# A change to a kernel

A Trainium2 kernel in raw Bass. Each change is traced through the code before it is run; then its result is given, and at the end why.

## The inputs

The reference program's inputs, by name, type and shape:

~~~text
x: float32 [64, 64, 256]
cond_8: float32 [64, 8]
L0_cond_W_base: float32 [256, 256]
L0_cond_b_base: float32 [256]
L0_cond_As: float32 [8, 16, 256]
L0_cond_Bs: float32 [8, 256, 16]
L0_ffn_gate_w: float32 [8, 256]
L0_ffn_w_gate: float32 [8, 256, 352]
L0_ffn_w_up: float32 [8, 256, 352]
L0_ffn_w_down: float32 [8, 352, 256]
L0_ffn_sw_gate: float32 [256, 704]
L0_ffn_sw_up: float32 [256, 704]
L0_ffn_sw_down: float32 [704, 256]
~~~

## The kernel

This version passes the check below. Parts that the changes do not touch are left out, as marked.

~~~python
from contextlib import ExitStack
import concourse.bass as bass
from concourse import mybir
F32 = mybir.dt.float32
F32R = mybir.dt.float32r
BF16 = mybir.dt.bfloat16
F16 = mybir.dt.float16
U16 = mybir.dt.uint16
I32 = mybir.dt.int32
ALU = mybir.AluOpType
ACT = mybir.ActivationFunctionType
AX = mybir.AxisListType
P = 128
TOPK = 2
LORA_SCALING = 2.0
ROUTED_SCALE = 2.5
def adaln_moe(nc, x, cond, w_base, b_base, lora_a, lora_b, gate_w, w_gate, w_up, w_down,
              sw_gate, sw_up, sw_down, out):
    NB, SEQ, D = x.shape
    E, RANK, _ = lora_a.shape
    F = w_gate.shape[2]
    FS = sw_gate.shape[1]
    T = NB * SEQ
    NT = T // P
# ... lines 25 to 27 left out
    FULL = F // P
    REST = F - FULL * P
    FC = FULL + 1
    NBLK = (TOPK * T + E * (P - 1)) // P
    NBLKP = NBLK + NBLK % 2
    GT = 512
    TG = GT // P
    NG = T // GT
# ... lines 36 to 38 left out
    NC = SFULL + 1
    SW = 2 * FS
    NPG = 5
    NPRE = NPG * NC
    UE = NPRE
    UP = NPRE + NBLK
    TURN = 12
    WARM = 14
# ... lines 47 to 60 stand in the diff
        def sem(name):
            return ctx.enter_context(nc.semaphore(name))
        bank = [ctx.enter_context(nc.psum_tensor(f"bank{i}", [P, 512], F32)) for i in range(8)]
        ident = sb("ident", [P, P])
# ... lines 65 to 70 stand in the diff
        with ExitStack() as own:
            sg_own = sb("sg_own", [P, K, SW], F32, own)
            sd_own = sb("sd_own", [P, NC, D], F32, own)
        sg_l = sb("sg_l", [P, K, SW], F32R)
        sd_l = sb("sd_l", [P, NC, D], F32R)
        xs_h = [sb("xs_h1", [P, K, GT], F32R)]
        with ExitStack() as own:
            xs_w = [sb("xs_w1", [P, K, GT], F32, own)]
        xs_l = [sb("xs_l1", [P, K, GT], F32R)]
        raw = sb("raw", [P, 2 * K, GT], U16)
        with ExitStack() as proj:
            xt_h = [sb(f"xt_h{i}", [P, K, GT], F32R, proj) for i in range(2)]
            xt_l = [sb(f"xt_l{i}", [P, K, GT], F32R, proj) for i in range(2)]
            x1_half = [sb(f"x1_half{i}", [P, TG, 2 * D], U16, proj) for i in range(2)]
        gt_h = [sb(f"gt_h{i}", [P, GT], F32R) for i in range(2)]
        gt_l = [sb(f"gt_l{i}", [P, GT], F32R) for i in range(2)]
# ... lines 87 to 102 stand in the diff
        with ExitStack() as own:
            rt_w = [sb(f"rt_w{i}", [P, D], F32, own) for i in range(2)]
        rt_l = [sb(f"rt_l{i}", [P, D], F32R) for i in range(2)]
        y_sb = sb("y_sb", [P, TG, D])
        GU, DN = K * 2 * F, FC * D
        REC = GU + DN
        HI, LO = 0, E * REC
        PAD = NT // 2
        R3 = [P, NT, E]
        def inside(what, at, shapes):
            with ExitStack() as own:
                sb(f"pad_{what}", [P, at], F32, own)
                return [sb(name, shape, dt, own) for name, shape, dt in shapes]
        w_own = inside("own", LO, [(f"w_own{e}", [P, REC], F32) for e in range(E)])
        xin0, xin1, x1_0, x1_1 = inside("a", HI + 4 * REC, [
            (f"{n}{i}", [P, TG, d], F32) for n, d in (("xin", D), ("x1_", DX)) for i in range(2)])
# ... lines 119 to 124 left out
        assert 2 * TG * (D + DX) + 32 <= 2 * REC
        assert 2 * GT + 2 * K * (ER + DX) + 3 * DX + NB + 96 <= 2 * REC
# ... lines 127 to 130 left out
        tri, ones, step128, upto, iota_pad, iota_blk, down_e, mark, upto0, upto1, pos = inside("d", LO + 6 * REC, [
            ("tri", [P, P], BF16), ("ones", [P, P], BF16), ("step128", [P, NT], F32), ("upto", [P, E, E], F32),
            ("iota_pad", [P, PADS], F32), ("iota_blk", [P, NBLKP], F32), ("down_e", [P, E], F32),
            ("mark", [P, PAD + NT + 1, E], BF16), ("upto_tile0", [P, PAD + NT, E], BF16),
            ("upto_tile1", [P, PAD + NT, E], BF16), ("pos", R3, F32)])
        upto_tile = [upto0, upto1]
        assert 2 * K * GT <= REC
        assert NT * E + 2 * P + NT + E * E + NBLKP + E + (PAD + NT + 1) * E * 3 // 2 + 112 <= REC
# ... lines 139 to 141 left out
        prob, prob2, tmp, hot0, hot1 = inside("f", HI + 7 * REC, [
            ("prob", R3, F32), ("prob2", R3, F32), ("tmp", R3, BF16), ("hot0", R3, BF16), ("hot1", R3, BF16)])
        hot = [hot0, hot1]
        red, ee, bend, bbase, tokens_to, pad_cmp, pads_f, slot_f, blk_cmp, blk_ef = inside("g", LO + 7 * REC, [
            ("red", [P, NT], F32), ("ee", [P, E, E], F32), ("bend", [P, E], F32), ("bbase", [P, E], F32),
            ("tokens_to", [P, E], F32), ("pad_cmp", [P, PADS, E], F32), ("pads_f", [P, PADS], F32),
            ("slot_f", [P, TOPK, NT], F32), ("blk_cmp", [1, NBLKP, E], BF16), ("blk_ef", [1, NBLKP], F32)])
        with ExitStack() as own:
            raw_p = sb("raw_p", [P, 2 * K, GT], U16, own)
            xs_h.append(sb("xs_h2", [P, K, GT], F32R, own))
            with ExitStack() as whole:
                xs_w.append(sb("xs_w2", [P, K, GT], F32, whole))
            xs_l.append(sb("xs_l2", [P, K, GT], F32R, own))
            acc = [sb(f"acc{j}", [P, TG, D], F32, own) for j in range(NG)]
            pick = [[sb(f"pick{c}_{j}", [P, TG, D], F32, own) for j in range(NG)] for c in range(TOPK)]
        assert K * GT * 3 + NG * 3 * TG * D <= 2 * E * REC
        w_all = sb("w_all", [P, 2, E, REC], F32R)
        s_ident, s_const = sem("s_ident"), sem("s_const")
        s_dg, s_da, s_dw, s_db, s_dc, s_dbias, s_dcond = (sem(f"s_d{n}") for n in ("g", "a", "w", "b", "c", "bias", "cond"))
        s_gT, s_aT, s_cT, s_fold = sem("s_gT"), sem("s_aT"), sem("s_cT"), sem("s_fold")
        s_cond, s_gate, s_ath, s_atl, s_wer = (sem(f"s_{n}") for n in ("cond", "gate", "ath", "atl", "wer"))
        s_wah, s_wal, s_bh, s_bl, s_bg = (sem(f"s_{n}") for n in ("wah", "wal", "bh", "bl", "bg"))
        s_xin = [sem(f"s_xin{i}") for i in range(2)]
        s_tx, s_txh, s_txl = sem("s_tx"), sem("s_txh"), sem("s_txl")
        s_H, s_hw, s_hwh, s_hwl = sem("s_H"), sem("s_hw"), sem("s_hwh"), sem("s_hwl")
        s_p, s_x1, s_half = sem("s_p"), sem("s_x1"), sem("s_half")
        s_x1st = [sem(f"s_x1st{i}") for i in range(2)]
        s_sraw = [sem(f"s_sraw{i}") for i in range(K + 1)]
        s_shi, s_slo = sem("s_shi"), sem("s_slo")
        s_wraw = [sem(f"s_wraw{n}") for n in range(E)]
        s_whi, s_wlo = sem("s_whi"), sem("s_wlo")
        s_pool = sem("s_pool")
        s_raw, s_word, s_xsh, s_xsl = sem("s_raw"), sem("s_word"), sem("s_xsh"), sem("s_xsl")
        s_G, s_U, s_act, s_g, s_gh, s_gl = (sem(f"s_{n}") for n in ("G", "U", "act", "mul", "gh", "gl"))
        s_D, s_first, s_fin = sem("s_D"), sem("s_first"), sem("s_fin")
        s_res, s_base = sem("s_res"), sem("s_base")
# ... lines 178 to 186 stand in the diff
        s_y = sem("s_y")
        s_sc = [sem(f"s_sc{i}") for i in range(4)]
        s_acc = [sem(f"s_acc{j}") for j in range(NG)]
        s_mix, s_emix, s_out = sem("s_mix"), sem("s_emix"), sem("s_out")
        block = ctx.enter_context(nc.Block())
        TX, MAIN, HB = bank[0:2], [bank[2], bank[3], bank[4], bank[6]], bank[5]
        G_B, U_B, Y_B = [bank[0], bank[2]], [bank[1], bank[3]], bank[4:6]
        RANK_B = bank[6]
        NB_AT = (NT + 1) * E
        PC_AT = NB_AT + E
        IOTA_AT = PC_AT + E
        assert IOTA_AT + NBLKP <= 512
# ... lines 199 to 203 left out
        def n_up(u):
            if u < NPRE:
# ... lines 206 to 223 left out
        def routed_part(e, i):
            lo, rows_of = ((0, P), (2 * F, P), (GU, P), (GU + FULL * D, REST))[i]
            hi = (2 * F, 4 * F, GU + FULL * D, REC)[i]
            return (w_own[e][0:rows_of, lo:hi], w_all[0:rows_of, 0, e, lo:hi], w_all[0:rows_of, 1, e, lo:hi])
# ... lines 228 to 236 stand in the diff
                if i >= 2:
                    sp.wait_ge(s_tx, 2 * (i - 1))
                sp.dma_start(xin[i % 2][:], x_rows[i * GT:(i + 1) * GT, :].rearrange("(t p) d -> p t d", p=P)
                             ).then_inc(s_xin[i % 2], 16)
# ... lines 241 to 251 left out
            def load_expert(e):
                for w, c in ((w_gate, 0), (w_up, F)):
                    sp.dma_start(w_own[e][:, 0:GU].rearrange("p (k f) -> p k f", k=K)[:, :, c:c + F],
# ... lines 255 to 258 left out
                sp.dma_start(dn[0:REST, FULL, :], w_down[e][FULL * P:F, :]).then_inc(s_wraw[e], 16)
            def store_x1(i):
                sp.wait_ge(s_half, 2 * (i + 1))
                sp.dma_start(x1_dram[i * GT:(i + 1) * GT, :].rearrange("(t p) d -> p t d", p=P), x1_half[i % 2][:]
                             ).then_inc(s_x1st[i % 2], 16)
            def load_raw(j, to):
                sp.wait_ge(s_x1st[j % 2], 16 * (j // 2 + 1))
# ... lines 266 to 277 stand in the diff
                sp.dma_start_transpose(turned[i % 4][:], slot_dram[i * P:(i + 1) * P, 0:2 * D]).then_inc(s_turn[i % 4], 16)
            load_x(0)
            sp.dma_start(base_raw[:], w_base.rearrange("(k p) c -> p k c", p=P)).then_inc(s_dw, 16)
            sp.dma_start(g_raw[:], gate_w).then_inc(s_dg, 16)
            sp.dma_start(b_row[:], b_base.rearrange("(k p) -> k p", p=P)).then_inc(s_dc, 16)
            sp.dma_start(bias[:, 0:D], b_base.rearrange("(a o) -> a o", a=1).broadcast_to([P, D])).then_inc(s_dbias, 16)
# ... lines 284 to 286 left out
            for i in range(NG):
                if i + 3 < NG:
# ... lines 289 to 295 left out
                if i == 3:
                    load_raw(0, raw)
                if i == NG - 1:
                    load_raw(1, raw)
                store_x1(i)
            def load_res(j):
                if j >= 1:
                    sp.wait_ge(s_base, 16 * j)
                sp.dma_start(y_sb[:], x_rows[j * GT:(j + 1) * GT, :].rearrange("(t p) d -> p t d", p=P)).then_inc(s_res, 16)
            def store_base(j):
                sp.wait_ge(s_fin, 2 * (j + 1))
                sp.dma_start(base_dram[j * GT:(j + 1) * GT, :].rearrange("(t p) d -> p t d", p=P), y_sb[:]).then_inc(s_base, 16)
            load_expert(2)
            sp.wait_ge(s_exp_in, NG)
# ... lines 310 to 346 stand in the diff
                sp.dma_start(acc[j][:], start[j * GT:(j + 1) * GT, :].rearrange("(t p) d -> p t d", p=P)).then_inc(s_acc[j], 16)
                for c in range(TOPK):
                    r = c * T + j * GT
                    sp.dma_start(pick[c][j][:], y_dram[r:r + GT, :].rearrange("(t p) d -> p t d", p=P)).then_inc(s_acc[j], 16)
# ... lines 351 to 356 left out
            def store_early(j):
                sp.wait_ge(s_emix, TOPK * TG * (j + 1))
# ... lines 359 to 361 left out
            load_raw(NPG + 1, raw_p)
            for i in range(4):
                sp.wait_ge(s_sc[i], 16 * ((NBLK - i + 3) // 4))
# ... lines 365 to 368 left out
            load_raw(NPG + 2, raw_p)
# ... lines 370 to 380 left out
            last = NG - 1
            for n, (first, end) in ((0, (0, 2)), (2, (3, 4))):
                sp.wait_ge(s_fin, 2 * last + n + 1)
                r = last * GT
                sp.dma_start(out_rows[r + first * P:r + end * P, :].rearrange("(t p) d -> p t d", p=P),
                             acc[last][:, first:end, :]).then_inc(s_out, 16)
            sp.wait_ge(s_out, 16 * (2 * (NG - NPG) + 1 + NPG))
        @block.gpsimd
        def _(pool):
            n_pool = [0]
            def link(ins):
                n_pool[0] += 1
                ins.then_inc(s_pool, 1)
                pool.wait_ge(s_pool, n_pool[0])
            def before_dma():
                pool.wait_ge(s_pool, n_pool[0])
                n_pool[0] += 1
                pool.tensor_tensor(spare[0:1, 1:2], spare[0:1, 0:1], spare[0:1, 0:1], ALU.add).then_inc(s_pool, 1)
            pool.memset(spare[:], 0.0)
            link(pool.memset(ident[:], 1.0))
            pool.affine_select(out=ident[:], in_=ident[:], compare_op=ALU.is_equal, fill=0.0, base=0,
                               pattern=[[-1, P]], channel_multiplier=1).then_inc(s_ident, 1)
            small = dict(allow_small_or_imprecise_dtypes=True)
# ... lines 404 to 409 stand in the diff
            link(pool.affine_select(out=tri[:], in_=tri[:], compare_op=ALU.is_gt, fill=0.0, base=0,
                                    pattern=[[1, P]], channel_multiplier=-1))
            link(pool.memset(upto[:], 1.0))
            link(pool.affine_select(out=upto[:], in_=upto[:], compare_op=ALU.is_ge, fill=0.0, base=0,
                                    pattern=[[1, E], [-1, E]], channel_multiplier=0))
# ... lines 415 to 417 left out
            pool.memset(mark[:, PAD + NT, :], 0.0).then_inc(s_const, 1)
# ... lines 419 to 423 left out
            def routed_low(e):
                for i in range(N_PART):
                    own_ap, hi, lo = routed_part(e, i)
                    pool.wait_ge(s_whi, TURN_OF[e] * N_PART + i + 1)
                    pool.tensor_tensor(lo, own_ap, hi.bitcast(F32), ALU.subtract).then_inc(s_wlo, 1)
            def split_low(j):
                b = xs_of(j)
                for k in range(K):
# ... lines 432 to 457 stand in the diff
            while d < NT:
                dst = upto_tile[step % 2]
                link(pool.tensor_tensor(dst[:, PAD:PAD + NT, :], src[:, PAD:PAD + NT, :],
                                        src[:, PAD - d:PAD + NT - d, :], ALU.add))
# ... lines 462 to 484 stand in the diff
                scatter(i)
            for j in range(NPG + 1, NG):
                split_low(j)
        @block.tensor
        def _(pe):
            def turn_x(i):
# ... lines 491 to 493 left out
                for k in range(K):
                    for t in range(TG):
# ... lines 496 to 507 left out
            def main(i, t):
                if i >= 1:
                    pe.wait_ge(s_x1, TG * (i - 1) + t + 1)
# ... lines 511 to 554 left out
            for o in range(K):
                mm = pe.matmul(bank[6][:, 4 * E:5 * E], gate_t[:, K * E + o:K * E + o + 1].broadcast_to([P, P]),
                               gate_t[:, o * E:(o + 1) * E], start=(o == 0), stop=(o == K - 1))
            mm.then_inc(s_fold, 1)
            for i in range(NG):
# ... lines 560 to 566 left out
                else:
                    for t in range(3):
                        main(i, t)
                    if i + 1 < NG:
# ... lines 571 to 582 left out
            def gate(j, c):
# ... lines 584 to 590 left out
                elif u == 1:
                    pe.wait_ge(s_x1, NT)
                elif u < NPRE or u > UP + 1:
# ... lines 594 to 598 left out
            def up(j, c):
                u = unit(j, c)
                if c < SFULL:
                    if 2 <= u < NPRE or u > UP + 1:
                        pe.wait_ge(s_gl, u - 1)
                    into(U_B[c % 2], j, SFULL + c, s_U)
            def down(j, c):
# ... lines 606 to 609 left out
                for t in range(TG):
                    if (j, c, t) == (NG - 1, NC - 1, 2):
# ... lines 612 to 623 left out
            def rank():
                pe.wait_ge(s_const, 1)
                pe.wait_ge(s_sums, 1)
                W = (NT + 1) * E
                sums = upto_tile[(NT.bit_length() - 2) % 2]
# ... lines 629 to 632 left out
            order = [(j, c) for j in range(NG) for c in range(NC)]
            for u, (j, c) in enumerate(order[:NPRE]):
# ... lines 635 to 640 left out
            down(*order[NPRE - 2])
            pe.wait_ge(s_wlo, N_PART * E)
            pe.wait_ge(s_blk, 1)
            def expert_of(b):
                _, es = nc.values_load_multi_w_load_instructions(
                    blk_e[0:1, bass.ds(b, 1)], engines=[mybir.EngineType.PE], min_val=0, max_val=E - 1,
# ... lines 647 to 654 left out
            def e_gate_up(i, par, e, following):
                pe.wait_ge(s_rtl, i + 1)
                e_next = e
                for to, c, ready in ((EG, 0, s_G), (EU, F, s_U)):
                    for k in range(K):
                        wh, wl = (w_all[:, h, bass.ds(e, 1), k * 2 * F + c:k * 2 * F + c + F]
                                  .rearrange("p e f -> p (e f)") for h in range(2))
                        mm = three_pass(pe, to[:, 0:F], rt_h[par][:, k * P:(k + 1) * P], rt_l[par][:, k * P:(k + 1) * P],
# ... lines 663 to 667 left out
            def e_down(i, par, e):
# ... lines 669 to 671 left out
                for c in range(FC):
                    n = P if c < FULL else REST
                    cols = slice(c * P, (c + 1) * P)
                    both = w_all[0:n, :, bass.ds(e, 1), GU + c * D:GU + (c + 1) * D].rearrange("p h e d -> p h (e d)")
                    high = w_all[0:n, 0, bass.ds(e, 1), GU + c * D:GU + (c + 1) * D].rearrange("p e d -> p (e d)")
# ... lines 677 to 688 left out
            down(*order[NPRE - 1])
            e_step(1, 1, before, expert, None)
            n_turns = (NBLK - 3) // TURN
# ... lines 692 to 699 left out
            for n in range(i, NBLK):
                before, expert = expert, e_step(n, n % 2, before, expert, None if n + 1 == NBLK else n + 1)
            e_turn_g(NBLK - 1)
            for v, (j, c) in enumerate(order[NPRE:]):
                gate(j, c)
                if v >= 2:
                    down(*order[NPRE + v - 2])
                if v == 0:
                    e_down(NBLK - 1, (NBLK - 1) % 2, before)
# ... lines 709 to 712 left out
        def _(sc):
# ... lines 714 to 726 left out
            def hw_high(i):
                sc.wait_ge(s_hw, i + 1)
                if i >= 1:
                    sc.wait_ge(s_p, TG * i)
# ... lines 731 to 740 left out
            def halves(i, h):
                sc.wait_ge(s_x1, TG * (i + 1))
                if i >= 2:
                    sc.wait_ge(s_x1st[i % 2], 16 * (i // 2))
                words = x1[i % 2][:].bitcast(U16).rearrange("p t (d h) -> p t d h", h=2)
                sc.copy(x1_half[i % 2][:, :, h * D:(h + 1) * D], words[:, :, 0:D, h]).then_inc(s_half, 1)
            def word(j, k, h):
# ... lines 748 to 751 left out
                words = xs_w[b][:, k, :].bitcast(U16).rearrange("p (t h) -> p t h", h=2)
                sc.copy(words[:, :, h], (raw if j <= NPG else raw_p)[:, 2 * h + k, :]).then_inc(s_word, 1)
# ... lines 754 to 774 left out
            def router_exp(i):
                sc.wait_ge(s_exp_in, i + 1)
                rows_of = slice(i * TG, (i + 1) * TG)
                sc.activation(prob[:, rows_of, :], pos[:, rows_of, :], ACT.Exp).then_inc(s_exp, 1)
            for i in range(NG):
# ... lines 780 to 785 left out
                if i + 1 < NG:
# ... lines 787 to 797 left out
            router_exp(NG - 1)
# ... lines 799 to 814 left out
            def r_word_high(i):
                sc.wait_ge(s_turn[i % 4], 16 * (i // 4 + 1))
                if i >= 2:
                    sc.wait_ge(s_U, n_up(UE + i - 2))
                words = rt_w[i % 2][:].bitcast(U16).rearrange("p (k s h) -> p k s h", k=K, h=2)
                sc.copy(words[:, :, :, 1], turned[i % 4][:, K:2 * K, :]).then_inc(s_rhi, 1)
            def r_high(i):
                sc.wait_ge(s_rlo, i + 1)
                sc.wait_ge(s_rhi, i + 1)
                sc.copy(rt_h[i % 2][:], rt_w[i % 2][:]).then_inc(s_rth, 1)
# ... lines 825 to 827 left out
            def e_silu(i):
                sc.wait_ge(s_G, UE + i + 1)
                sc.wait_ge(s_g, UE + i)
                sc.activation(act[:, 0:F], EG[:, 0:F], ACT.Silu).then_inc(s_act, 1)
            silu(0, 0)
            halves(NG - 1, 0)
            g_high(0, 0)
            halves(NG - 1, 1)
# ... lines 836 to 839 left out
            for u in range(1, NPRE):
                j, c = divmod(u, NC)
                silu(j, c)
                g_high(j, c)
                if c in (1, 2) and j + 1 < NPG:
                    split(j + 1, c - 1)
                if u in high_at:
# ... lines 847 to 858 stand in the diff
                e_high(i - 1)
                if i + 1 < NBLK:
                    r_high(i + 1)
                if 8 <= i < 14:
# ... lines 863 to 868 left out
            e_high(NBLK - 1)
            for u in range(UP, UP + (NG - NPG) * NC):
# ... lines 871 to 873 left out
                if c in (1, 2) and j + 1 < NG:
                    split(j + 1, c - 1)
            sc.wait_ge(s_fin, 2 * (NG - 1) + 2)
            sc.dma_start(out_rows[T - 2 * P:T - P, :], acc[NG - 1][:, 2, :]).then_inc(s_out, 16)
        @block.vector
        def _(v):
            v.wait_ge(s_dcond, 16)
            v.tensor_scalar(cond_er[:].rearrange("b (e r) -> b e r", e=E),
                            cond_in[:].rearrange("b (e r) -> b e r", r=1).broadcast_to([NB, E, RANK]),
                            LORA_SCALING, None, ALU.mult).then_inc(s_cond, 1)
# ... lines 884 to 890 left out
            def lora_weigh(i):
# ... lines 892 to 894 left out
                w = w_er[:, i * GB:(i + 1) * GB].rearrange("p (b o) -> p b o", o=1).broadcast_to([P, GB, SEQ])
                v.tensor_tensor(HB[:, 0:GT].rearrange("p (b o) -> p b o", b=GB),
                                HB[:, 0:GT].rearrange("p (b o) -> p b o", b=GB), w, ALU.mult).then_inc(s_hw, 1)
# ... lines 898 to 900 left out
            def add_bias(i, t):
                v.wait_ge(s_p, TG * i + t + 1)
# ... lines 903 to 908 left out
                v.tensor_tensor(x1[i % 2][:, t, :], MAIN[t][:, 0:DX], bias[:], ALU.add).then_inc(s_x1, 1)
# ... lines 910 to 916 left out
            def link(ins, cost=2):
                count[0] += 1
                ins.then_inc(s_r, 1)
                v.wait_ge(s_r, count[0])
                return cost
            def small(ins):
                return link(ins, cost=1)
            def logits_less_max(i):
                of, rows_of = x1[i % 2][:, :, D:DX], slice(i * TG, (i + 1) * TG)
                v.wait_ge(s_x1, TG * (i + 1))
                link(v.tensor_reduce(red[:, rows_of], of, AX.X, ALU.max))
                v.tensor_tensor(pos[:, rows_of, :], of, red[:, rows_of].rearrange("p (t o) -> p t o", o=1)
                                .broadcast_to([P, TG, E]), ALU.subtract).then_inc(s_exp_in, 1)
            for i in range(NG):
# ... lines 931 to 938 left out
                if i + 1 < NG:
                    x_low(i + 1, 0)
                add_bias(i, 1)
                if i + 1 < NG:
# ... lines 943 to 945 left out
            logits_less_max(NG - 1)
            def over_e(a):
                return a[:].rearrange("p (t o) -> p t o", o=1).broadcast_to([P, NT, E])
            def routing():
                v.wait_ge(s_const, 1)
                v.wait_ge(s_exp, NG)
                yield link(v.tensor_reduce(red[:], prob[:], AX.X, ALU.add))
                yield link(v.reciprocal(red[:], red[:]))
                yield link(v.tensor_tensor(prob[:], prob[:], over_e(red), ALU.mult))
                for c, p in enumerate((prob, prob2)):
                    yield link(v.tensor_reduce(top_v[c][:], p[:], AX.X, ALU.max))
                    yield link(v.tensor_tensor(tmp[:], p[:], over_e(top_v[c]), ALU.is_equal))
                    yield link(v.tensor_tensor(tmp[:], tmp[:], down_e[:].rearrange("p (o e) -> p o e", o=1)
                                               .broadcast_to([P, NT, E]), ALU.mult))
                    yield link(v.tensor_reduce(red[:], tmp[:], AX.X, ALU.max))
                    yield link(v.tensor_tensor(hot[c][:], tmp[:], over_e(red), ALU.is_equal))
                    if c == 0:
                        yield link(v.scalar_tensor_tensor(out=prob2[:].rearrange("p t e -> p (t e)"),
                                                          in0=hot[0][:].rearrange("p t e -> p (t e)"), scalar=-2.0,
                                                          in1=prob[:].rearrange("p t e -> p (t e)"),
                                                          op0=ALU.mult, op1=ALU.add), 3)
                v.tensor_tensor(mark[:, PAD:PAD + NT, :], hot[0][:], hot[1][:], ALU.add).then_inc(s_mark, 1)
                yield 1
            def weights():
                yield small(v.tensor_tensor(red_w[:], top_v[0][:], top_v[1][:], ALU.add))
                yield small(v.tensor_scalar(red_w[:], red_w[:], 1e-20, None, ALU.add))
                yield link(v.reciprocal(red_w[:], red_w[:]))
                for c in range(TOPK):
                    yield small(v.tensor_tensor(top_w[c][:], top_v[c][:], red_w[:], ALU.mult))
                    ins = v.tensor_scalar(top_w[c][:], top_w[c][:], ROUTED_SCALE, None, ALU.mult)
                    yield small(ins) if c == 0 else 1
                ins.then_inc(s_top_w, 1)
            def places():
                v.wait_ge(s_rank, 1)
                nb, ranks, n_of = RANK_B[:, NB_AT:NB_AT + E], RANK_B[:, 0:NT * E], RANK_B[:, NT * E:(NT + 1) * E]
                pads_to = RANK_B[:, PC_AT:PC_AT + E]
                over = tmp[:].rearrange("p t e -> p (t e)").rearrange("p (e t) -> p e t", e=E)
                yield link(v.tensor_tensor(over, RANK_B[:, NT * E:(NT + 1) * E].rearrange("p (e o) -> p e o", o=1)
                                           .broadcast_to([P, E, NT]),
                                           step128[:].rearrange("p (o t) -> p o t", o=1).broadcast_to([P, E, NT]),
                                           ALU.is_gt))
                yield link(v.tensor_reduce(nb, over, AX.X, ALU.add))
                yield small(v.tensor_tensor(ee[:], upto[:],
                                            nb.rearrange("p (o e) -> p o e", o=1).broadcast_to([P, E, E]), ALU.mult))
# ... lines 990 to 995 stand in the diff
                yield small(v.tensor_tensor(tokens_to[:], n_of, tokens_to[:], ALU.subtract))
                yield small(v.tensor_tensor(pads_to, tokens_to[:], bbase[:], ALU.add))
                yield small(v.tensor_tensor(pad_cmp[:],
                                            iota_pad[:].rearrange("p (b o) -> p b o", o=1).broadcast_to([P, PADS, E]),
                                            pads_to.rearrange("p (o e) -> p o e", o=1).broadcast_to([P, PADS, E]), ALU.is_ge))
                yield small(v.tensor_tensor(pad_cmp[:], n_of.rearrange("p (o e) -> p o e", o=1).broadcast_to([P, PADS, E]),
# ... lines 1002 to 1015 stand in the diff
                                           RANK_B[0:1, IOTA_AT:IOTA_AT + NBLKP].rearrange("p (b o) -> p b o", o=1)
                                           .broadcast_to([1, NBLKP, E]),
                                           bend[0:1, :].rearrange("p (o e) -> p o e", o=1).broadcast_to([1, NBLKP, E]),
                                           ALU.is_ge), 4)
                yield link(v.tensor_reduce(blk_ef[:], blk_cmp[:], AX.X, ALU.add), 4)
                v.tensor_scalar(blk_e[:], blk_ef[:], float(E - 1), None, ALU.min).then_inc(s_blk, 1)
                yield 1
# ... lines 1023 to 1025 left out
            def mul(j, c):
                u = unit(j, c)
                v.wait_ge(s_act, u + 1)
                if c < SFULL:
                    v.wait_ge(s_U, n_up(u))
                    v.tensor_tensor(U_B[c % 2][:, 0:GT], U_B[c % 2][:, 0:GT], act[:], ALU.mult).then_inc(s_g, 1)
                else:
                    v.tensor_tensor(G_B[c % 2][0:HALF, 0:GT], G_B[c % 2][HALF:P, 0:GT], act[HALF:P, :], ALU.mult
                                    ).then_inc(s_g, 1)
            def g_low(j, c):
# ... lines 1036 to 1039 left out
                elif j < NG - 1:
# ... lines 1041 to 1047 left out
            def final(j, to):
                for h in range(2):
# ... lines 1050 to 1053 left out
                    if j == NG - 1 and h == 1:
                        for t in range(2):
                            v.tensor_tensor(to[:, 2 + t, :], Y_B[1][:, t * D:(t + 1) * D], to[:, 2 + t, :], ALU.add
                                            ).then_inc(s_fin, 1)
                    else:
                        rows_of = to[:, 2 * h:2 * h + 2, :].rearrange("p t d -> p (t d)")
                        v.tensor_tensor(rows_of, Y_B[h][:, 0:2 * D], rows_of, ALU.add).then_inc(s_fin, 1)
            def base(j):
                v.wait_ge(s_res, 16 * (j + 1))
                final(j, y_sb)
            def r_word_low(i):
                v.wait_ge(s_turn[i % 4], 16 * (i // 4 + 1))
                if i >= 2:
                    v.wait_ge(s_U, n_up(UE + i - 2))
                words = rt_w[i % 2][:].bitcast(U16).rearrange("p (k s h) -> p k s h", k=K, h=2)
                v.tensor_copy(words[:, :, :, 0], turned[i % 4][:, 0:K, :]).then_inc(s_rlo, 1)
            def r_low(i):
                v.wait_ge(s_rth, i + 1)
                v.tensor_tensor(rt_l[i % 2][:], rt_w[i % 2][:], rt_h[i % 2][:].bitcast(F32), ALU.subtract
                                ).then_inc(s_rtl, 1)
# ... lines 1074 to 1077 left out
            def rows_low(j, k):
                b = xs_of(j)
                v.wait_ge(s_xsh, 2 * j + k + 1)
                v.tensor_tensor(xs_l[b][:, k, :], xs_w[b][:, k, :], xs_h[b][:, k, :].bitcast(F32), ALU.subtract
                                ).then_inc(s_xslv, 1)
# ... lines 1083 to 1089 stand in the diff
                mul(j, c)
                for steps, at in ((todo, steps_at), (place, places_at)):
                    some(steps, at.get(u, (0, 0))[0])
                g_low(j, c)
                if c == 0 and j >= 1:
                    base(j - 1)
                for steps, at in ((todo, steps_at), (place, places_at)):
                    some(steps, at.get(u, (0, 0))[1])
                if c in (2, 3) and j + 1 in BY_V:
                    rows_low(j + 1, c - 2)
                if u in low_at:
                    e, i = low_at[u]
                    weights_low(e, i)
# ... lines 1103 to 1111 stand in the diff
                if i >= 1:
                    v.wait_ge(s_gT_e, i)
                v.tensor_tensor(g[:, 0:F], EU[:, 0:F], act[:, 0:F], ALU.mult).then_inc(s_g, 1)
            def e_low(i):
                v.wait_ge(s_gh, UE + i + 1)
                v.tensor_tensor(gt_l[i % 2][:, 0:FC * P], TB[:, 0:FC * P], gt_h[i % 2][:, 0:FC * P].bitcast(F32),
                                ALU.subtract).then_inc(s_gl, 1)
            def e_y(i):
                v.wait_ge(s_D, UE + i + 1)
                if i < 4:
                    v.wait_ge(s_base, 16 * NPG)
# ... lines 1123 to 1128 stand in the diff
            base(NPG - 1)
            for i in range(1, NBLK):
                if i + 1 < NBLK:
                    r_word_low(i + 1)
                if i >= 2:
                    e_y(i - 2)
                e_low(i - 1)
# ... lines 1136 to 1141 stand in the diff
            def mix(j, to, picks, counted, before, some_of):
                for n in some_of:
                    c, t = divmod(n, TG)
                    if c == 1:
                        v.wait_ge(counted, before + t + 1)
                    v.scalar_tensor_tensor(out=to[:, t, :], in0=picks[c][:, t, :], scalar=top_w[c][:, j * TG + t:j * TG + t + 1],
                                           in1=to[:, t, :], op0=ALU.mult, op1=ALU.add).then_inc(counted, 1)
            def sums(j, first, end):
                v.wait_ge(s_acc[j], 16 * (1 + TOPK))
                counted, before = (s_emix, TOPK * TG * j) if j < NPG else (s_mix, TOPK * TG * (j - NPG))
                mix(j, acc[j], [pick[c][j] for c in range(TOPK)], counted, before, range(first, end))
# ... lines 1153 to 1158 left out
            for n in range((NG - NPG) * NC):
                j, c = NPG + n // NC, n % NC
                mul(j, c)
                if (j, c) in one_at:
                    of, first = one_at[(j, c)]
                    sums(of, first, first + 1)
                g_low(j, c)
                if c == 0 and j > NPG:
                    v.wait_ge(s_mix, TOPK * TG * (j - NPG))
# ... lines 1168 to 1170 left out
            v.wait_ge(s_mix, TOPK * TG * (NG - NPG))
            final(NG - 1, acc[NG - 1])
_INS = ['x', 'cond_8', 'L0_cond_W_base', 'L0_cond_b_base', 'L0_cond_As', 'L0_cond_Bs', 'L0_ffn_gate_w',
        'L0_ffn_w_gate', 'L0_ffn_w_up', 'L0_ffn_w_down', 'L0_ffn_sw_gate', 'L0_ffn_sw_up', 'L0_ffn_sw_down']
def kernel(**inputs):
# ... lines 1176 to 1181 left out
    for name in _INS:
        a = _np.ascontiguousarray(inputs[name])
        arrays[f"in_{name}_dram"] = a
        args.append(nc.dram_tensor(f"in_{name}_dram", a.shape, _mybir.dt.from_np(a.dtype), kind="ExternalInput").ap())
    args.append(nc.dram_tensor("out_0_dram", inputs['x'].shape, _mybir.dt.float32, kind="ExternalOutput").ap())
# ... lines 1187 to 1189 left out
~~~

## The check

Each version is built for the chip and then run in the instruction-level simulator with its race detector on. The run must end, and the outputs must be finite and agree with the reference within bounds. A version can fail by a data race, a semaphore race, a deadlock, NaN or inf, wrong values, a read of memory that it has not written, or a refusal by the build. The simulator fills memory that was never written with NaN and refuses most reads of bytes that still belong to an earlier tile. The race detector takes semaphore waits and drains, with what follows from them, as order. Queue order serves between TensorE's matmuls and transposes, except in the row-tile case below; on another engine it does not order a compute instruction's write after an earlier compute instruction's read, whatever the distance. It also counts as data races, when nothing orders them, two engines on one PSUM bank and 32-partition quadrant, reads included; two matmuls from different row tiles of one tiling mode into one bank and quadrant; and two Pool instructions in which different Q7 cores both read or both write the same 16 partitions, the cores being counted from each operand's start partition. A wait on an engine's compute instruction covers its earlier compute instructions. Most reads of SBUF or PSUM bytes last written under another tensor's name are refused, padding included.

## Change 1, to the kernel above

~~~diff
--- before.py
+++ after.py
@@ -47,14 +47,13 @@
     RANK_AT = 5
     PADS = NBLK - TOPK * T // P
     ROW = 2 * D + 16
-    N_STAGE = 4
     assert K == 2 and ER == P and E == 8 and HALF == 64 and GT % SEQ == 0 and NG == 8 and NC == 6
     x_rows = x.rearrange("b s d -> (b s) d")
     out_rows = out.rearrange("b s d -> (b s) d")
     x1_dram = nc.dram_tensor("x1_halves", (T, 2 * D), U16, kind="Internal").ap()
     base_dram = nc.dram_tensor("base_rows", (NPG * GT, D), F32, kind="Internal").ap()
     slot_dram = nc.dram_tensor("slot_rows", (NBLK * P, ROW), U16, kind="Internal").ap()
-    y_dram = nc.dram_tensor("y_rows", (TOPK * T + PADS * P, D), F32, kind="Internal").ap()
+    y_dram = nc.dram_tensor("y_rows", (TOPK * T + NBLK * P, D), F32, kind="Internal").ap()
     with ExitStack() as ctx:
         def sb(name, shape, dt=F32, where=ctx):
             return where.enter_context(nc.sbuf_tensor(name, shape, dt))
@@ -65,6 +64,8 @@
         spare = sb("spare", [1, 4])
         top_w = [sb(f"top_w{c}", [P, NT]) for c in range(TOPK)]
         dst_i = sb("dst_i", [P, NBLK], I32)
+        came = sb("came", [P, NBLK, 2], U16)
+        pad_i = sb("pad_i", [P, PADS], I32)
         blk_e = sb("blk_e", [1, NBLKP], I32)
         sg_h = sb("sg_h", [P, K, SW], F32R)
         sd_h = sb("sd_h", [P, NC, D], F32R)
@@ -87,16 +88,16 @@
         with ExitStack() as own:
             sb("act_of_block", [P, F], F32, own)
             g = sb("g", [P, F], F32, own)
+            empty = sb("empty", [P, ROW], U16, own)
+            assert F * 4 + ROW <= 4 * GT
         act = sb("act", [P, GT])
         with ExitStack() as own:
-            ids = sb("ids", [P, TOPK, NT], I32, own)
-            pad_ids = sb("pad_ids", [P, PADS], I32, own)
+            marks = sb("marks", [P, NT, 2], U16, own)
             slot_i = sb("slot_i", [P, TOPK, NT], I32, own)
-            pad_i = sb("pad_i", [P, PADS], I32, own)
             top_v = [sb(f"top_v{c}", [P, NT], F32, own) for c in range(TOPK)]
             red_w = sb("red_w", [P, NT], F32, own)
-            stage = [sb(f"stage{i}", [P, TOPK, ROW], U16, own) for i in range(N_STAGE)]
-        assert NT * 7 + PADS * 2 + N_STAGE * ROW <= GT + 8 * D
+            stage = [sb(f"stage{i}", [P, TG, ROW], U16, own) for i in range(2)]
+        assert NT * 6 + TG * ROW <= GT + 8 * D
         sb("act_end", [P, GT])
         turned = [sb(f"turned{i}", [P, 2 * K, P], U16) for i in range(4)]
         rt_h = [sb(f"rt_h{i}", [P, D], F32R) for i in range(2)]
@@ -178,9 +179,10 @@
         s_r, s_exp, s_exp_in = sem("s_r"), sem("s_exp"), sem("s_exp_in")
         s_mark, s_sums, s_rank = sem("s_mark"), sem("s_sums"), sem("s_rank")
         s_pad_i, s_slot_i, s_blk, s_top_w = sem("s_pad_i"), sem("s_slot_i"), sem("s_blk"), sem("s_top_w")
-        s_stage = [sem(f"s_stage{i}") for i in range(N_STAGE)]
-        s_put = [sem(f"s_put{i}") for i in range(N_STAGE)]
-        s_dst = sem("s_dst")
+        s_stage = [sem(f"s_stage{i}") for i in range(2)]
+        s_put = [sem(f"s_put{i}") for i in range(4)]
+        s_pad = [sem(f"s_pad{i}") for i in range(PADS)]
+        s_came, s_dst, s_ids = sem("s_came"), sem("s_dst"), sem("s_ids")
         s_turn = [sem(f"s_turn{i}") for i in range(4)]
         s_xslv = sem("s_xslv")
         s_rlo, s_rhi, s_rth, s_rtl, s_gT_e = sem("s_rlo"), sem("s_rhi"), sem("s_rth"), sem("s_rtl"), sem("s_gT_e")
@@ -228,9 +230,9 @@
         N_PART = 4
         BY_V = (2, 3, 4)
         TURN_OF = [0, 1, 2, 3, 4, 5, 7, 6]
-        def pads_in(b):
-            return len(range(b, PADS, N_STAGE))
-        STORE_AT = (6, 9, 18, 28)
+        def all_put(n):
+            return s_put[n % 4], 16 * TOPK * TG * (n // 4 + 1)
+        STORE_AT = (2, 5, 7)
         @block.sync
         def _(sp):
             def load_x(i):
@@ -266,12 +268,15 @@
                 if 1 <= j <= NPG or j >= NPG + 2:
                     sp.wait_ge(s_xsh, 2 * j)
                 sp.dma_start_transpose(to[:], x1_dram[j * GT:(j + 1) * GT, :]).then_inc(s_raw, 16)
-            def load_stage(t):
-                b = t % N_STAGE
-                sp.wait_ge(s_put[b], 16 * (pads_in(b) + TOPK * (t // N_STAGE)))
-                sp.dma_start(stage[b][:, :, 0:2 * D], x1_dram[t * P:(t + 1) * P, :].rearrange("(o p) d -> p o d", o=1)
-                             .broadcast_to([P, TOPK, 2 * D])).then_inc(s_stage[b], 16)
+            def load_stage(n):
+                b = n % 2
+                if n >= 2:
+                    sp.wait_ge(*all_put(n - 2))
+                sp.dma_start(stage[b][:, :, 0:2 * D], x1_dram[n * GT:(n + 1) * GT, :].rearrange("(t p) d -> p t d", p=P)
+                             ).then_inc(s_stage[b], 16)
             def turn_rows(i):
+                if i < PADS:
+                    sp.wait_ge(s_pad[i], 16)
                 if i >= 4:
                     sp.wait_ge(s_rlo, i - 3)
                     sp.wait_ge(s_rhi, i - 3)
@@ -310,37 +315,33 @@
             for i in range(2):
                 sp.wait_ge(s_x1st[i], 16 * (NG // 2))
             load_res(0)
+            load_stage(0)
+            load_stage(1)
             load_expert(3)
             load_raw(2, raw)
             load_expert(4)
             load_expert(5)
             store_base(0)
             load_res(1)
-            for t in range(4):
-                load_stage(t)
             sp.wait_ge(s_blk, 1)
             load_expert(7)
             load_expert(6)
-            for t in range(4, NT):
-                if t in STORE_AT:
-                    j = STORE_AT.index(t)
-                    if j >= 1:
-                        store_base(j)
-                        load_res(j + 1)
+            load_raw(3, raw)
+            for n in range(2, NG):
+                load_stage(n)
+                if n in STORE_AT:
+                    j = STORE_AT.index(n) + 1
+                    store_base(j)
+                    load_res(j + 1)
                     if j + 3 <= NPG:
                         load_raw(j + 3, raw)
-                load_stage(t)
-            for b in range(N_STAGE):
-                sp.wait_ge(s_put[b], 16 * (pads_in(b) + TOPK * (NT // N_STAGE)))
+            for n in range(NG - 4, NG):
+                sp.wait_ge(*all_put(n))
             sp.wait_ge(s_top_w, 1)
             for i in range(4):
                 turn_rows(i)
-            sp.dma_start(dst_i[:].bitcast(U16).rearrange("p (b h) -> p b h", h=2),
-                         slot_dram[:, 2 * D:2 * D + 2].rearrange("(b p) h -> p b h", p=P)).then_inc(s_dst, 16)
-            for i in range(4, 6):
-                turn_rows(i)
             store_base(NPG - 1)
-            for i in range(6, NBLK):
+            for i in range(4, NBLK):
                 turn_rows(i)
             def load_sums(j):
                 start = base_dram if j < NPG else x_rows
@@ -404,6 +405,7 @@
             pool.iota(down_e[:], pattern=[[-1, E]], base=E, channel_multiplier=0, **small)
             pool.iota(step128[:], pattern=[[P, NT]], base=0, channel_multiplier=0, **small)
             pool.iota(iota_pad[:], pattern=[[P, PADS]], base=0, channel_multiplier=1, **small)
+            pool.iota(dst_i[:], pattern=[[P, NBLK]], base=0, channel_multiplier=1)
             pool.iota(iota_blk[:], pattern=[[1, NBLKP]], base=0, channel_multiplier=0, **small)
             pool.memset(ones[:], 1.0)
             link(pool.memset(tri[:], 1.0))
@@ -432,26 +434,15 @@
                     pool.wait_ge(s_xsh, 2 * j + k + 1)
                     pool.tensor_tensor(xs_l[b][:, k, :], xs_w[b][:, k, :], xs_h[b][:, k, :].bitcast(F32),
                                        ALU.subtract).then_inc(s_xsl, 1)
-            def number(b):
-                return stage[b][:, :, 2 * D:2 * D + 2].bitcast(I32)
-            def put(b, c, where):
-                pool.indirect_dma_start(slot_dram, bass.IndirectOffsetOnAxis(ap=where, axis=0),
-                                        stage[b][:, c, :], None).then_inc(s_put[b], 16)
+            def into_slots(rows, where, done):
+                pool.indirect_dma_start(slot_dram, bass.IndirectOffsetOnAxis(ap=where, axis=0), rows, None).then_inc(done, 16)
             for i in range(N_SPART):
                 shared_low(i)
             split_low(0)
             routed_low(0)
             pool.wait_ge(s_x1, NT)
-            pool.iota(ids[:], pattern=[[T, TOPK], [P, NT]], base=0, channel_multiplier=1)
-            link(pool.iota(pad_ids[:], pattern=[[P, PADS]], base=TOPK * T, channel_multiplier=1))
-            for i in range(2):
-                pool.wait_ge(s_x1st[i], 16 * (NG // 2))
-            for b in range(N_STAGE):
-                ins = pool.memset(stage[b][:], 0)
-            link(ins)
-            for n in range(PADS):
-                b, c = n % N_STAGE, n // N_STAGE
-                link(pool.tensor_copy(number(b)[:, c, :], pad_ids[:, n:n + 1]))
+            link(pool.iota(slot_i[:, 0, :], pattern=[[P, NT]], base=0, channel_multiplier=1))
+            pool.tensor_copy(marks[:, :, 0], slot_i[:, 0, :]).then_inc(s_ids, 1)
             split_low(1)
             pool.wait_ge(s_mark, 1)
             src, d, step = mark, 1, 0
@@ -462,23 +453,35 @@
                 src, d, step = dst, 2 * d, step + 1
             assert d == 2 * PAD and src is upto_tile[(step - 1) % 2]
             pool.tensor_copy(spare[0:1, 3:4], spare[0:1, 0:1]).then_inc(s_sums, 1)
-            routed_low(1)
+            for i in range(2):
+                pool.wait_ge(s_x1st[i], 16 * (NG // 2))
+            for b in range(2):
+                ins = pool.memset(stage[b][:, :, 2 * D + 2:ROW], 0)
+            link(ins)
+            pool.wait_ge(s_slot_i, 1)
+            for n in range(NG):
+                b = n % 2
+                pool.wait_ge(s_stage[b], 16 * (n // 2 + 1))
+                link(pool.tensor_copy(stage[b][:, :, 2 * D:2 * D + 2], marks[:, n * TG:(n + 1) * TG, :]))
+                for r in range(TG):
+                    t = n * TG + r
+                    for c in range(TOPK):
+                        into_slots(stage[b][:, r, :], slot_i[:, c, t:t + 1], s_put[n % 4])
+                    if (n, r) == (NG - 1, 1):
+                        pool.wait_ge(*all_put(n - 1))
+                        pool.wait_ge(s_top_w, 1)
+                        link(pool.memset(empty[:].bitcast(F32), 0.0))
+                        link(pool.iota(empty[:, 2 * D:2 * D + 2].bitcast(I32), pattern=[[0, 1]], base=T - 2 ** 16,
+                                       channel_multiplier=0))
             pool.wait_ge(s_pad_i, 1)
             for n in range(PADS):
-                put(n % N_STAGE, n // N_STAGE, pad_i[:, n:n + 1])
-            pool.wait_ge(s_slot_i, 1)
-            for t in range(NT):
-                b = t % N_STAGE
-                pool.wait_ge(s_stage[b], 16 * (t // N_STAGE + 1))
-                link(pool.tensor_copy(number(b), ids[:, :, t:t + 1]))
-                for c in range(TOPK):
-                    put(b, c, slot_i[:, c, t:t + 1])
+                into_slots(empty[:], pad_i[:, n:n + 1], s_pad[n])
+            pool.wait_ge(s_dst, 1)
             def scatter(i):
                 pool.wait_ge(s_y, i + 1)
                 before_dma()
                 pool.indirect_dma_start(y_dram, bass.IndirectOffsetOnAxis(ap=dst_i[:, i:i + 1], axis=0),
                                         y_sb[:, i % 4, :], None).then_inc(s_sc[i % 4], 16)
-            pool.wait_ge(s_dst, 16)
             for i in range(NBLK):
                 if i == 14:
                     split_low(NPG)
@@ -847,12 +850,16 @@
                     e, i = high_at[u]
                     routed_high(e, i)
                     routed_high(e, i + 1)
-                if u == NPRE - 2:
-                    r_word_high(0)
-                    r_high(0)
+            r_word_high(0)
+            r_high(0)
             r_word_high(1)
             e_silu(0)
             r_high(1)
+            for n in range(NG - 4, NG):
+                sc.wait_ge(*all_put(n))
+            for n in range(PADS):
+                sc.wait_ge(s_pad[n], 16)
+            sc.dma_start(came[:], slot_dram[:, 2 * D:2 * D + 2].rearrange("(b p) n -> p b n", p=P)).then_inc(s_came, 16)
             for i in range(1, NBLK):
                 if i + 1 < NBLK:
                     r_word_high(i + 1)
@@ -990,6 +997,16 @@
                 yield small(v.tensor_reduce(bend[:], ee[:], AX.X, ALU.add))
                 yield small(v.tensor_tensor(bbase[:], bend[:], nb, ALU.subtract))
                 yield small(v.tensor_scalar(bbase[:], bbase[:], float(P), None, ALU.mult))
+                yield link(v.tensor_tensor(ranks.rearrange("p (t e) -> p t e", e=E), ranks.rearrange("p (t e) -> p t e", e=E),
+                                           bbase[:].rearrange("p (o e) -> p o e", o=1).broadcast_to([P, NT, E]),
+                                           ALU.add))
+                for c in range(TOPK):
+                    yield link(v.tensor_tensor(prob[:], ranks.rearrange("p (t e) -> p t e", e=E), hot[c][:], ALU.mult))
+                    yield link(v.tensor_reduce(slot_f[:, c, :], prob[:], AX.X, ALU.add))
+                v.wait_ge(s_ids, 1)
+                v.tensor_copy(marks[:, :, 1], slot_f[:, 0, :])
+                v.tensor_copy(slot_i[:], slot_f[:]).then_inc(s_slot_i, 1)
+                yield 1
                 yield small(v.tensor_tensor(ee[:], upto[:],
                                             n_of.rearrange("p (o e) -> p o e", o=1).broadcast_to([P, E, E]), ALU.mult))
                 yield small(v.tensor_reduce(tokens_to[:], ee[:], AX.X, ALU.add))
@@ -1002,14 +1019,6 @@
                                             pad_cmp[:], ALU.mult))
                 yield small(v.tensor_reduce(pads_f[:], pad_cmp[:], AX.X, ALU.add))
                 v.tensor_tensor(pad_i[:], pads_f[:], iota_pad[:], ALU.add).then_inc(s_pad_i, 1)
-                yield 1
-                yield link(v.tensor_tensor(ranks.rearrange("p (t e) -> p t e", e=E), ranks.rearrange("p (t e) -> p t e", e=E),
-                                           bbase[:].rearrange("p (o e) -> p o e", o=1).broadcast_to([P, NT, E]),
-                                           ALU.add))
-                for c in range(TOPK):
-                    yield link(v.tensor_tensor(prob[:], ranks.rearrange("p (t e) -> p t e", e=E), hot[c][:], ALU.mult))
-                    yield link(v.tensor_reduce(slot_f[:, c, :], prob[:], AX.X, ALU.add))
-                v.tensor_copy(slot_i[:], slot_f[:]).then_inc(s_slot_i, 1)
                 yield 1
                 yield small(v.tensor_copy(RANK_B[:, IOTA_AT:IOTA_AT + NBLKP], iota_blk[:]))
                 yield link(v.tensor_tensor(blk_cmp[:],
@@ -1083,7 +1092,7 @@
             todo, place, weigh = routing(), places(), weights()
             steps_at = {0: (0, 8), 1: (3, 6), 2: (3, 6), 3: (1, 0)}
             places_at = {4: (0, 4), 5: (3, 6), 6: (3, 6), 7: (3, 8), 8: (3, 1000)}
-            low_at = {10: (2, 0), 11: (2, 2), 13: (3, 0), 14: (3, 2), 16: (4, 0), 17: (4, 2), 19: (5, 0), 20: (5, 2),
+            low_at = {9: (1, 0), 10: (1, 2), 11: (2, 2), 13: (2, 0), 14: (3, 2), 15: (3, 0), 16: (4, 0), 17: (4, 2), 19: (5, 0), 20: (5, 2),
                       22: (7, 0), 23: (7, 2), 26: (6, 0), 27: (6, 2)}
             for u in range(NPRE):
                 j, c = divmod(u, NC)
@@ -1103,9 +1112,6 @@
                     weights_low(e, i + 1)
                 if u == NPRE - 5:
                     some(weigh, 1000)
-                if u == NPRE - 2:
-                    r_word_low(0)
-                    r_low(0)
             def e_mul(i):
                 v.wait_ge(s_act, UE + i + 1)
                 v.wait_ge(s_U, n_up(UE + i))
@@ -1123,6 +1129,17 @@
                 else:
                     v.wait_ge(s_sc[i % 4], 16 * (i // 4))
                 v.tensor_reduce(y_sb[:, i % 4, :], YE[i % 2][:, 0:2 * D].rearrange("p (h d) -> p d h", h=2), AX.X, ALU.add).then_inc(s_y, 1)
+            def destinations():
+                v.wait_ge(s_came, 16)
+                token, first = came[:, :, 0], came[:, :, 1]
+                beyond = empty[:, 0:2 * NBLK].bitcast(I32)
+                v.scalar_tensor_tensor(out=beyond, in0=first, scalar=float(2 ** 16 - 1), in1=dst_i[:],
+                                       op0=ALU.is_equal, op1=ALU.mult)
+                link(v.tensor_tensor(dst_i[:], first, dst_i[:], ALU.not_equal))
+                link(v.scalar_tensor_tensor(out=dst_i[:], in0=dst_i[:], scalar=float(T), in1=token, op0=ALU.mult, op1=ALU.add))
+                v.tensor_tensor(dst_i[:], dst_i[:], beyond, ALU.add).then_inc(s_dst, 1)
+            r_word_low(0)
+            r_low(0)
             r_word_low(1)
             e_mul(0)
             r_low(1)
@@ -1136,6 +1153,8 @@
                 if i + 1 < NBLK:
                     r_low(i + 1)
                 e_mul(i)
+                if i == 2:
+                    destinations()
             e_y(NBLK - 2)
             e_low(NBLK - 1)
             e_y(NBLK - 1)
~~~

### Trace

1. Hunks in order.
- `N_STAGE` goes; `y_dram` grows to `TOPK * T + NBLK * P` rows.
- New `came` (U16); `pad_i` becomes a lasting tensor.
- New `empty` [P, ROW] U16 after `g`, overlaid on `act` and what follows it.
- `ids`, `pad_ids` give way to `marks`; `stage` becomes two [P, TG, ROW] tiles.
- Semaphores: two `s_stage`, four `s_put`, `s_pad[i]`, `s_came`, `s_ids`; `all_put`; `STORE_AT = (2, 5, 7)`.
- SP: `load_stage(n)` per group, `turn_rows` waits `s_pad[i]`, the `dst_i` load goes.
- Pool: iota into `dst_i`, `marks`, new put loop, fill of `empty`, pad puts, `s_dst` wait at 1; `routed_low(1)` goes.
- ScalarE: `r_word_high(0)`, `r_high(0)` move after the loop; DMA into `came`.
- VectorE: slot steps move ahead in `places`; `low_at` takes expert 1; `destinations()` at `i == 2`.

2. Sizes. NG = 8, GT = 512: T = 4096, NT = 32, TG = 4. NBLK = (8192 + 8·127)//128 = 71, PADS = 71 − 64 = 7, NPRE = 30. K = 2 and `turned` [P, 4, P] over 2·D columns give D = 256, ROW = 528. The assert reads 192 + 2112 = 2304 ≤ 512 + 2048 = 2560. F is defined by input; `[0:FC * P]` in a bank bounds it at 511.

3. Put counts. Group n issues TG·TOPK = 8 DMAs on `s_put[n % 4]`, 128 in all. `all_put(0..3)` = 128, `all_put(4..7)` = 256. Can group 4's increments meet a wait for 128 on `s_put[0]`? Group 4 waits `s_stage[0] >= 48`, the load of which waits `all_put(2)`, issued on SP after `load_stage(2)` passed `all_put(0)`. Groups 5, 6, 7 follow the same chain behind `all_put(1)`, `(2)`, `(3)`. Pool's `all_put(6)` is the final 256. The counts are unambiguous.

4. Stage reuse. `load_stage(n)` overwrites `stage[b]` after `all_put(n - 2)`. Pool's copy of `marks` into columns 512:514 follows `s_stage[b] >= 16 * (n // 2 + 1)` (16, 16, 32, ... 64), hence group n − 2's puts. Columns 514:528 are set by the linked memset, so each put reads a fully written row. `load_stage(0)`, `(1)` follow both `s_x1st` waits at 64, which also free any `x1_half` bytes below.

5. `marks` and `slot_i`. Pool writes `slot_i[:, 0, :]` by a linked iota, copies it to `marks[:, :, 0]` and raises `s_ids`. VectorE overwrites `slot_i` after `v.wait_ge(s_ids, 1)`. `slot_f` is linked. `marks[:, :, 1]` is written before the copy that raises `s_slot_i`; a wait on that copy covers it. Slots reach 71·128 − 1 = 9087 and fit U16. Closed by `pool.wait_ge(s_slot_i, 1)`.

6. Where `empty` lies. From the start of `act`: `act_of_block` 4F bytes, `g` 4F bytes, `empty` at byte 8F for 1056 bytes. `act` holds 2048 bytes. The assert in bytes is 8F + 2·ROW ≤ 8·GT, so `empty` ends inside 4096. For F ≥ 256 it starts past `act`; F ≤ 380 by the assert. `(GU + FULL * D, REST)` and `hi = 4 * F` do not fix F. The region after `act`: `marks` 128 B (2048–2176), `slot_i` 256, `top_v` 2 × 128, `red_w` 128, to 2816; `stage0` from 2816 for 4224 B. So `empty` covers the tail of the small tensors or the head of `stage0`. The memset waits `all_put(6)`, the last reader of `stage0`, and `s_top_w`, which covers `top_v` and `red_w`.

7. Does `empty` overlap `slot_i` (2176–2432) while group 7's puts read it? That needs 8F < 2432, F < 304. The fill is placed at `(n, r) == (7, 1)`, before the puts r = 2, 3 read `slot_i[:, c, 30..31]`. With F = 352 (FS = 704 = 5·128 + 64, matching NC = 6 and HALF = 64 at twice F) `empty` starts at 2816, exactly at `stage0`.

8. `g` against the small tensors. With F = 352, `g` spans 1408–2816 and covers `marks`, `slot_i`, `top_v`, `red_w`. `e_mul(0)` writes it after `r_low(0)`, behind `s_turn[0]`, which SP issues after `all_put(4..7)` and `s_top_w`. Pad puts read `pad_i`, now outside the overlay, and `empty`, past `g`. Ordered.

9. `turn_rows`. It reads `slot_dram` block i after all token puts and `s_pad[i]`. Do pad put n's rows lie only in block n? `pad_i = pads_f + iota_pad`, with `iota_pad` = 128n + p and `pads_f` a sum of `n_of` over experts. Pad number q goes to slot q plus the tokens of the experts up to and including its own, about a thousand rows on or more. For n = 0, the first pads land at the tail of expert 0's blocks, near slot 1024, block 8, and the rest further on. Pad put n writes rows ≥ 128n, so block i can only hold rows from puts n ≤ i, and those waits are cumulative on SP; from i = 6 all seven are covered. True addresses are ordered. The race detector may count the whole `slot_dram` as an indirect DMA's destination; the Trainium skill does not say. Unwaited token puts and pad puts already share that destination, so no finding rests on it.

10. `came`. ScalarE waits the final `all_put` counts and all seven `s_pad` before the DMA; 71·128 four-byte runs over 16 engines stay far below 65,535. All 9088 slots are written: 8192 tokens and 896 pads.

11. `destinations()`. `beyond` aliases `empty`, written after `s_came`, which follows the pad puts that read it. The first instruction reads `in1=dst_i[:]` and carries no increment and no link. The next, `v.tensor_tensor(dst_i[:], first, dst_i[:], ALU.not_equal)`, writes `dst_i`. Is that write ordered after the read? No wait or drain lies between them: `link` waits only after the second instruction. The check states that outside TensorE queue order does not order a write after an earlier read, whatever the distance. This is a write-after-read race on `dst_i` on VectorE, on every schedule. The later read of `beyond` is covered by the links.

12. Values in `destinations`. The pad word T − 65536 = 0xFFFF1000 gives token 4096, first 65535; its row is T + T + slot, at most 17279, below 8192 + 9088 = 17280. Tokens get t or T + t. `dst_i`'s iota precedes `s_const`, which VectorE waits on. Mixed U16 and I32 operands on VectorE stay below 2^24; whether the builder accepts them, the Trainium skill does not say.

13. Removed blocks and progress. `routed_low(1)` raised `s_wlo` four times; `weights_low` for expert 1 at u = 9, 10 takes over, its body and `high_at` being left out. Pool waits `s_dst` before `scatter(0)`; `destinations` at i = 2 precedes `e_y(4)`, the first wait on `s_sc`. ScalarE issues the `came` DMA before its loop, needing only puts. Puts of groups 3, 6 sit behind `store_base(1)`, `(2)` on SP, which need `s_fin` from early groups; `load_raw(3)`, `(4)`, `(5)` come at n < 2, 2, 5. `s_top_w` rises at u = 25, whose group 4 rows load at n = 2. No cycle appears.

14. Weighing. The certain fault is step 11's unordered write of `dst_i` after the read by the preceding VectorE instruction. Earlier possibilities are a builder refusal of the integer operands and a semaphore complaint around `s_wlo`, which rests on unseen lines. The forecast is a data race.

Verdict before the run: it fails with a data race (chance of passing: 14 in 100).

### Result

The version passed the check.

## Why change 1 passed

A near version failed with a data race:

~~~text
RaceCondition: Single-core race (core 0)
WRITE(y_rows) without proper synchronization with prior op WRITE(y_rows) that updates s_sc2 to 272, but this WRITE only waited on s_sc2 >= 256. Both are SDMA packets (numbered per (queue, engine) ring, over the whole run, in the order their producers registered them): prior is packet #137 on SWDGE queue 0 (qPoolDynamic) engine 10; current is packet #138 on SWDGE queue 0 (qPoolDynamic) engine 10: same ring (engine 10), but no packet from #137 up to (not including) #138 carries DMB or WB, and a bit on the later packet itself orders nothing before it. Remedy: DMB or WB on the earlier packet (or o [cut]
[cut]
~~~

From that version to this one:

~~~diff
--- before.py
+++ after.py
@@ -54,5 +54,5 @@
     base_dram = nc.dram_tensor("base_rows", (NPG * GT, D), F32, kind="Internal").ap()
     slot_dram = nc.dram_tensor("slot_rows", (NBLK * P, ROW), U16, kind="Internal").ap()
-    y_dram = nc.dram_tensor("y_rows", (TOPK * T + P, D), F32, kind="Internal").ap()
+    y_dram = nc.dram_tensor("y_rows", (TOPK * T + NBLK * P, D), F32, kind="Internal").ap()
     with ExitStack() as ctx:
         def sb(name, shape, dt=F32, where=ctx):
@@ -473,5 +473,5 @@
                         link(pool.memset(empty[:].bitcast(F32), 0.0))
                         link(pool.iota(empty[:, 2 * D:2 * D + 2].bitcast(I32), pattern=[[0, 1]], base=T - 2 ** 16,
-                                       channel_multiplier=1))
+                                       channel_multiplier=0))
             pool.wait_ge(s_pad_i, 1)
             for n in range(PADS):
@@ -1132,7 +1132,11 @@
             def destinations():
                 v.wait_ge(s_came, 16)
-                link(v.tensor_tensor(dst_i[:], came[:, :, 1], dst_i[:], ALU.not_equal))
-                v.scalar_tensor_tensor(out=dst_i[:], in0=dst_i[:], scalar=float(T), in1=came[:, :, 0],
-                                       op0=ALU.mult, op1=ALU.add).then_inc(s_dst, 1)
+                token, first = came[:, :, 0], came[:, :, 1]
+                beyond = empty[:, 0:2 * NBLK].bitcast(I32)
+                v.scalar_tensor_tensor(out=beyond, in0=first, scalar=float(2 ** 16 - 1), in1=dst_i[:],
+                                       op0=ALU.is_equal, op1=ALU.mult)
+                link(v.tensor_tensor(dst_i[:], first, dst_i[:], ALU.not_equal))
+                link(v.scalar_tensor_tensor(out=dst_i[:], in0=dst_i[:], scalar=float(T), in1=token, op0=ALU.mult, op1=ALU.add))
+                v.tensor_tensor(dst_i[:], dst_i[:], beyond, ALU.add).then_inc(s_dst, 1)
             r_word_low(0)
             r_low(0)
~~~

The exposed place is the destination of pad rows in `scatter(i)`. `e_y(i)` waits `s_sc[i % 4]` at `16 * (i // 4)`, so a scatter is ordered only behind scatters i − 4 and earlier. Neighbouring scatters must therefore write disjoint `y_dram` rows.

In the near version, `channel_multiplier=1` gave a pad put from partition p of `empty` the token T + p and so the row 8192 + p, whichever block it landed in. The message's prior write raises `s_sc2` to 272, the 17th increment, which is scatter 66. The current write, likely scatter 67, inherited only `s_sc2 >= 256` from `e_y(66)`. Both blocks likely held a pad put from the same partition of `empty`. The message and the Trainium skill's "DMA: Bandwidth & Descriptors" agree on the deciding rule: sharing a ring does not order two DMAs' writes.

This version computes `beyond` as the slot number where `first` equals 65535 and adds it in `v.tensor_tensor(dst_i[:], dst_i[:], beyond, ALU.add)`. Each pad gets its own row, 8192 + slot, at most 17279 of 17280. Tokens take t or T + t. `load_sums` reads only rows below 8192, so the near collision likely touched no result.

The unlinked `dst_i` pair of step 11 stands in this passing version and not in the near one. On the chip it is not run.

The trace in hindsight. Step 11 decided the forecast: "This is a write-after-read race on `dst_i` on VectorE, on every schedule." Step 14 then called it "certain". The run ended with no report on that pair.

The step applied the check's sentence on writes after reads without asking whether it covers this form. The writer, `v.tensor_tensor(dst_i[:], first, dst_i[:], ALU.not_equal)`, is in place: it reads the bytes it overwrites, directly after the earlier reader on the same queue. That form is printed and may be the reason for the silence, but no message or other run shows it. The check's wording and the result disagree here. The Trainium skill's "VectorE: DVE Perf Modes" documents stale same-engine reads after writes and does not say anything of this order, so "possible" was the most the evidence allowed.

Step 12 had the right rows (17279 below 17280) but treated them as a bounds question only. It never asked whether scatters in flight together share a row. The other counts hold on recount.

To carry over. When a change recomputes the indices of indirect scatters that are ordered only several DMAs apart, check that filler rows get distinct destinations across blocks, not only that they stay in range. An unlinked VectorE read followed by an in-place update of the same tile went unreported here, so rank that pair as possible, not certain.
